# A change to a kernel

A Trainium2 kernel in Tile for eight cores. Each change is traced through the code before it is run; then its result is given, and at the end why.

## The inputs

From the reference program:

~~~python
kernel_name = 'mk_macaron_d2_jaxref_r8_775653'
~~~

The reference program's inputs, by name, type and shape, before any split over the cores:

~~~text
L0_attn_x: bfloat16 [8, 512, 128]
L0_attn_w_qkv: bfloat16 [128, 3072]
L0_attn_w_out: bfloat16 [1024, 128]
L0_attn_b_out: bfloat16 [128]
L0_attn_ln_gamma: bfloat16 [128]
L0_attn_ln_beta: bfloat16 [128]
L0_ffn_gate_w: bfloat16 [8, 128]
L0_ffn_w_up: bfloat16 [8, 256, 128]
L0_ffn_w_down: bfloat16 [8, 128, 256]
L0_ffn_expert_bias: bfloat16 [8]
L1_attn_W_qkv: bfloat16 [128, 3072]
L1_attn_b_qkv: bfloat16 [3072]
L1_attn_W_out: bfloat16 [1024, 128]
L1_attn_b_out: bfloat16 [128]
L1_ffn_router_w: bfloat16 [8, 128]
L1_ffn_wg: bfloat16 [8, 128, 512]
L1_ffn_wu: bfloat16 [8, 128, 512]
L1_ffn_wd: bfloat16 [8, 512, 128]
~~~

## The kernel

This version passes the check below.

~~~python
from contextlib import contextmanager
import numpy as np
import ml_dtypes
import concourse.bass as bass
from concourse import mybir
F32 = mybir.dt.float32
F16 = mybir.dt.float16
I32 = mybir.dt.int32
BF = mybir.dt.bfloat16
AF = mybir.ActivationFunctionType
OP = mybir.AluOpType
GROUPS = [list(range(8))]
CHUNKS0 = [(0, 2), (2, 2)]
CHUNKS1 = [(0, 2), (2, 2)]
AX = ("core_a", "core_b", "hbm")
PS = bass.MemoryType.PSUM
LNSET = "natural_log_exp_and_others"
def input_shard_spec():
    return {"L0_attn_x": (AX, None, None)}
def _consts():
    p = np.arange(128)
    c = np.arange(128)
    cols = []
    for dh in (32, 64):
        w = 8 if dh == 32 else 16
        sel = np.zeros((128, 4, 32))
        for i in range(32 // w):
            sel[:, i, i * w:(i + 1) * w] = 1.0
        cols.append(sel.reshape(128, -1))
        bs = np.zeros((128, 4, 128))
        for b4 in range(4):
            if dh == 32:
                bs[(c // 32) * 32 + b4 * 8, b4, c] = 1.0
            else:
                bs[(2 * (b4 % 2) + c // 64) * 32 + (b4 // 2) * 16, b4, c] = 1.0
        cols.append(bs.reshape(128, -1))
    bf = np.concatenate(cols, 1).astype(ml_dtypes.bfloat16)
    jsel = (p[:, None] // 8 == np.arange(16)[None, :]).astype(np.float32)
    jidx = (p[:, None] // 8).astype(np.float32)
    par = (p[:, None] // 32 % 2 == np.arange(2)[None, :]).astype(np.float32)
    f = np.concatenate([np.eye(128), jsel, jidx, par, jidx * 16.0 ** -np.arange(9)[None, :]], 1).astype(np.float32)
    hf = np.zeros((128, 8, 128))
    for e in range(8):
        hf[e, e, :] = 1.0
    return np.eye(128).astype(ml_dtypes.bfloat16), bf, f, np.eye(128).astype(np.float16), hf.reshape(128, -1)[0:8].astype(np.float16)
def kernel(tc, ins, outs):
    from contextlib import ExitStack
    with ExitStack() as es:
        _Kernel(tc, ins, outs, es).run()
class _Kernel:
    def __init__(self, tc, ins, outs, es):
        self.tc, self.nc, self.ins, self.outs = tc, tc.nc, ins, outs
        nc = tc.nc
        es.enter_context(nc.allow_low_precision(reason="bf16 operands"))
        pool = lambda name, bufs, **k: es.enter_context(tc.tile_pool(name=name, bufs=bufs, **k))
        self.cst = pool("cst", 1)
        self.wts = pool("wts", 1)
        self.act = pool("act", 1)
        self.wk = pool("wk", 2)
        self.big = pool("big", 1)
        self.phase = 0
        self.ps_g = pool("ps_g", 2, space=PS)
    @contextmanager
    def psum_pairs(self):
        self.phase += 1
        with self.tc.tile_pool(name="psA%d" % self.phase, bufs=1, space=PS, reuse_waits="tile") as p:
            self.dbl = [p.tile([128, 2, 512], F32, name="dbl%d" % i) for i in range(2)]
            self.one = [p.tile([128, 512], F32, name="one%d" % i) for i in range(2)]
            yield
    @contextmanager
    def psum_singles(self):
        self.phase += 1
        with self.tc.tile_pool(name="psB%d" % self.phase, bufs=1, space=PS, reuse_waits="tile") as p:
            self.sng = [p.tile([128, 512], F32, name="sng%d" % i) for i in range(6)]
            yield
    def bank(self, i):
        return self.dbl[i // 2][:, i % 2, :] if i < 4 else self.one[i - 4][:]
    def load(self):
        nc, ins, wts, cst = self.nc, self.ins, self.wts, self.cst
        S, G, V = nc.sync, nc.gpsimd, nc.vector
        nc.scalar.preload_act_table_set(LNSET)
        self.zero = cst.tile([128, 512], BF, name="zero")
        V.memset(self.zero[:], 0.0)
        x_bf = self.act.tile([128, 4, 128], BF, name="x_bf")
        S.dma_start(out=x_bf[:], in_=ins["L0_attn_x"][0].rearrange("(p t) d -> p t d", t=4))
        idn, bfc, fc, hid, hsel = _consts()
        hid_d = nc.inline_tensor(hid, name="chid")
        hsel_d = nc.inline_tensor(hsel, name="chsel")
        id_d = nc.inline_tensor(idn, name="cid")
        cb_d = nc.inline_tensor(bfc, name="cbf")
        cf_d = nc.inline_tensor(fc, name="cf32")
        idt = cst.tile([128, 128], BF, name="idt")
        S.dma_start(out=idt[:], in_=id_d[:])
        self.identb = idt[:]
        hidt = cst.tile([128, 128], F16, name="hidt")
        self.identh = hidt[:]
        sel8 = cst.tile([8, 8, 128], F16, name="sel8")
        self.sel8 = sel8[:]
        g0_n = wts.tile([8, 128], BF, name="g0_n")
        S.dma_start(out=g0_n[:], in_=ins["L0_ffn_gate_w"][:, :])
        S.dma_start(out=hidt[:], in_=hid_d[:])
        S.dma_start(out=sel8[:].rearrange("p e c -> p (e c)"), in_=hsel_d[:])
        nat = self.big.tile([128, 2, 2048], BF, name="nat", tag="Vt")
        up_n = nat[:, 0, :].rearrange("p (e c d) -> p e c d", e=8, c=2)
        S.dma_start(out=up_n, in_=ins["L0_ffn_w_up"].rearrange("e (p c) d -> p e c d", c=2))
        dn_n = nat[:, 1, :].rearrange("p (e h) -> p e h", e=8)
        S.dma_start(out=dn_n, in_=ins["L0_ffn_w_down"].rearrange("e d h -> d e h"))
        g1_n = wts.tile([8, 128], BF, name="g1_n")
        S.dma_start(out=g1_n[:], in_=ins["L1_ffn_router_w"][:, :])
        def bload(name, n):
            t = wts.tile([128, n], BF, name="b_" + name)
            G.dma_start(out=t[:], in_=ins[name][:].unsqueeze(0).to_broadcast([128, n]))
            return t
        self.ebias = bload("L0_ffn_expert_bias", 8)
        self.b0out = bload("L0_attn_b_out", 128)
        self.lng = bload("L0_attn_ln_gamma", 128)
        self.lnb = bload("L0_attn_ln_beta", 128)
        self.b1out = bload("L1_attn_b_out", 128)
        self.wqkv0 = wts.tile([128, 3072], BF, name="wqkv0")
        S.dma_start(out=self.wqkv0[:], in_=ins["L0_attn_w_qkv"][:, :])
        nb, nf = bfc.shape[1], fc.shape[1]
        cb = cst.tile([128, nb], BF, name="cb")
        cf = cst.tile([128, nf], F32, name="cf")
        S.dma_start(out=cb[:], in_=cb_d[:])
        S.dma_start(out=cf[:], in_=cf_d[:])
        o = 0
        self.sel, self.bsel = {}, {}
        for dh in (32, 64):
            self.sel[dh] = cb[:, o:o + 128].rearrange("p (b c) -> p b c", b=4)
            o += 128
            self.bsel[dh] = cb[:, o:o + 512].rearrange("p (b c) -> p b c", b=4)
            o += 512
        self.identf = cf[:, 0:128]
        self.jsel, self.jidx, self.hmask = cf[:, 128:144], cf[:, 144:145], cf[:, 145:147]
        self.jpow = cf[:, 147:156]
        self.wo0 = wts.tile([128, 8, 128], BF, name="wo0")
        S.dma_start(out=self.wo0[:], in_=ins["L0_attn_w_out"].rearrange("(b p) d -> p b d", p=128))
        self.wg = wts.tile([128, 8, 512], BF, name="wg")
        self.wu = wts.tile([128, 8, 512], BF, name="wu")
        self.wd = wts.tile([128, 8, 4, 128], BF, name="wd")
        S.dma_start(out=self.wg[:], in_=ins["L1_ffn_wg"].rearrange("e d f -> d e f"))
        S.dma_start(out=self.wu[:], in_=ins["L1_ffn_wu"].rearrange("e d f -> d e f"))
        S.dma_start(out=self.wd[:], in_=ins["L1_ffn_wd"].rearrange("e (p c) d -> p e c d", c=4))
        self.wqkv1 = wts.tile([128, 3072], BF, name="wqkv1")
        S.dma_start(out=self.wqkv1[:], in_=ins["L1_attn_W_qkv"][:, :])
        self.wo1 = wts.tile([128, 8, 128], BF, name="wo1")
        S.dma_start(out=self.wo1[:], in_=ins["L1_attn_W_out"].rearrange("(b p) d -> p b d", p=128))
        bqk = wts.tile([128, 16], BF, name="bqk")
        G.dma_start(out=bqk[:], in_=ins["L1_attn_b_qkv"][0:2048].rearrange("(b p) -> p b", p=128), allow_slow_non_contiguous=True)
        self.bqkf = wts.tile([128, 16], F32, name="bqkf")
        G.tensor_copy(out=self.bqkf[:], in_=bqk[:])
        self.bv = wts.tile([128, 1024], BF, name="bv")
        G.dma_start(out=self.bv[:], in_=ins["L1_attn_b_qkv"][2048:3072].unsqueeze(0).to_broadcast([128, 1024]))
        self.epst = cst.tile([128, 2], F32, name="epst")
        V.memset(self.epst[:, 0:1], 1e-5)
        V.memset(self.epst[:, 1:2], 1e-6)
        self.jsel16 = cst.tile([128, 16], F16, name="jsel16")
        G.tensor_copy(out=self.jsel16[:], in_=self.jsel)
        self.X = self.act.tile([128, 4, 128], F32, name="X")
        self.x_bf = x_bf
        self._w = (g0_n, g1_n, up_n, dn_n)
    def warm(self, n, bank):
        for _ in range(n):
            self.nc.tensor.matmul(bank, lhsT=self.zero[:, 0:128], rhs=self.zero[:], start=True, stop=True)
    def prep_gate(self, i):
        pt = self.ps_g.tile([128, 8], BF, name="ptg", tag="g")
        self.nc.tensor.transpose(pt[:], self._w[i][:], self.identb[0:8, 0:8])
        t = self.wts.tile([128, 8], BF, name="g%dT" % i)
        self.nc.vector.tensor_copy(out=t[:], in_=pt[:])
        self.gT.append(t)
    def prep_weights(self):
        nc, T, wts = self.nc, self.nc.tensor, self.wts
        up_n, dn_n = self._w[2:]
        self.upT = wts.tile([128, 16, 128], BF, name="upT")
        self.dnT = wts.tile([128, 16, 128], BF, name="dnT")
        for i in range(2):
            pt = self.ps_g.tile([128, 8, 128], BF, name="pt8", tag="g")
            for k in range(8):
                b = 8 * i + k
                T.transpose(pt[:, k, :], up_n[:, b // 2, b % 2, :], self.identb)
            (nc.scalar.copy if i else nc.vector.tensor_copy)(out=self.upT[:, 8 * i:8 * i + 8, :], in_=pt[:])
            self.warm(2, self.dbl[i][:, 0, :])
        for i in range(2):
            pt = self.ps_g.tile([128, 8, 128], BF, name="pt8", tag="g")
            for k in range(8):
                b = 8 * i + k
                T.transpose(pt[:, k, :], dn_n[:, b // 2, (b % 2)::2], self.identb)
            (nc.scalar.copy if i else nc.vector.tensor_copy)(out=self.dnT[:, 8 * i:8 * i + 8, :], in_=pt[:])
            self.warm(2, self.dbl[i][:, 0, :])
    def rsqrt(self, out, var, nt, eps):
        V, wk = self.nc.vector, self.wk
        v = wk.tile([128, 4], F32, name="nv", tag="nv")
        g = wk.tile([128, 4], I32, name="ng", tag="ng")
        y = wk.tile([128, 4], F32, name="ny", tag="ny")
        a = wk.tile([128, 4], F32, name="na", tag="na")
        v, g, y, a = v[:, 0:nt], g[:, 0:nt], y[:, 0:nt], a[:, 0:nt]
        V.tensor_scalar_add(out=v, in0=var, scalar1=eps)
        V.tensor_scalar(out=g, in0=v.bitcast(I32), scalar1=1, scalar2=None, op0=OP.logical_shift_right)
        V.tensor_scalar(out=y.bitcast(I32), in0=g, scalar1=-1, scalar2=0x5F3759DF, op0=OP.mult, op1=OP.add)
        for i in range(2):
            V.tensor_tensor(out=a, in0=y, in1=y, op=OP.mult)
            V.scalar_tensor_tensor(out=a, in0=a, scalar=-0.5, in1=v, op0=OP.mult, op1=OP.mult)
            V.scalar_tensor_tensor(out=out if i == 1 else y, in0=a, scalar=1.5, in1=y, op0=OP.add, op1=OP.mult)
    def stats(self, src, nt, epscol, newton=False):
        nc, V, A, wk = self.nc, self.nc.vector, self.nc.scalar, self.wk
        st = wk.tile([128, 4, 6], F32, name="st", tag="st", bufs=4)
        mv = wk.tile([128, 4, 2], F32, name="mv", tag="mv", bufs=4)
        for t in range(nt):
            V.bn_stats(out=st[:, t, :], in_=src[:, t, :])
        for t in range(nt):
            V.bn_aggr(out=mv[:, t, :], in_=st[:, t, :])
        rs = wk.tile([128, 4], F32, name="rs", tag="rs", bufs=4)
        yield
        if newton:
            self.rsqrt(rs[:, 0:nt], mv[:, 0:nt, 1], nt, (1e-5, 1e-6)[epscol])
        else:
            yield
            A.activation(rs[:, 0:nt], mv[:, 0:nt, 1], AF.Ln, bias=self.epst[:, epscol:epscol + 1])
            self.last_exp = A.activation(rs[:, 0:nt], rs[:, 0:nt], AF.Exp, scale=-0.5)
        return mv, rs
    def ln_slots(self, t0, nt, xhT, newton):
        nc, V, T, wk = self.nc, self.nc.vector, self.nc.tensor, self.wk
        X = self.X
        mv, rs = yield from self.stats(X[:, t0:t0 + nt, :], nt, 0, newton)
        if not newton:
            yield
        xh = wk.tile([128, 4, 128], BF, name="xh", tag="xh")
        for t in range(nt):
            V.tensor_scalar(out=xh[:, t, :], in0=X[:, t0 + t, :], scalar1=mv[:, t, 0:1], scalar2=rs[:, t:t + 1], op0=OP.subtract, op1=OP.mult)
        yield 2
        pt = self.ps_g.tile([128, 4, 128], BF, name="ptx", tag="g")
        for t in range(nt):
            T.transpose(pt[:, t, :], xh[:, t, :], self.identb)
        V.tensor_copy(out=xhT[:, t0:t0 + nt, :], in_=pt[:, 0:nt, :])
    def layernorm(self, t0, nt, xhT, src=None, newton=False):
        nc, V, T, wk = self.nc, self.nc.vector, self.nc.tensor, self.wk
        src = self.X if src is None else src
        g = self.stats(src[:, t0:t0 + nt, :], nt, 0, newton)
        while True:
            try:
                next(g)
            except StopIteration as e:
                mv, rs = e.value
                break
        xh = wk.tile([128, 4, 128], BF, name="xh", tag="xh")
        pt = self.ps_g.tile([128, 4, 128], BF, name="ptx", tag="g")
        for t in range(nt):
            V.tensor_scalar(out=xh[:, t, :], in0=src[:, t0 + t, :], scalar1=mv[:, t, 0:1], scalar2=rs[:, t:t + 1], op0=OP.subtract, op1=OP.mult)
            T.transpose(pt[:, t, :], xh[:, t, :], self.identb)
        V.tensor_copy(out=xhT[:, t0:t0 + nt, :], in_=pt[:, 0:nt, :])
    def new_xhT(self):
        return self.wk.tile([128, 4, 128], BF, name="xhT", tag="xhT", bufs=3)
    def logits(self, xhT, t0, nt, g):
        pl = self.ps_g.tile([128, 4, 8], F32, name="pl", tag="g")
        for t in range(nt):
            self.nc.tensor.matmul(pl[:, t, :], lhsT=xhT[:, t0 + t, :], rhs=g[:], start=True, stop=True)
        return pl[:, 0:nt, :]
    def l0_gate(self, pl, nt, tanh=False):
        nc, V, A, wk = self.nc, self.nc.vector, self.nc.scalar, self.wk
        sc = wk.tile([128, nt, 8], F32, name="sc", tag="sc%d" % nt)
        if tanh:
            A.activation(sc[:], pl, AF.Tanh, scale=0.5)
            V.tensor_scalar(out=sc[:], in0=sc[:], scalar1=0.5, scalar2=0.5, op0=OP.mult, op1=OP.add)
        else:
            A.activation(sc[:], pl, AF.Exp, scale=-1.0)
            yield
            V.tensor_scalar_add(out=sc[:], in0=sc[:], scalar1=1.0)
            V.reciprocal(out=sc[:], in_=sc[:])
        bi = wk.tile([128, nt, 8], F32, name="bi", tag="bi%d" % nt)
        V.tensor_tensor(out=bi[:], in0=sc[:], in1=self.ebias[:].unsqueeze(1).to_broadcast([128, nt, 8]), op=OP.add)
        m8 = wk.tile([128, nt, 8], F32, name="m8", tag="m8%d" % nt)
        for t in range(nt):
            V.max(out=m8[:, t, :], in_=bi[:, t, :])
        V.tensor_tensor(out=bi[:], in0=bi[:], in1=m8[:, :, 1:2].to_broadcast([128, nt, 8]), op=OP.is_ge)
        return bi, sc
    def l0_ffn_all(self):
        nc, V, A, T, G, wk = self.nc, self.nc.vector, self.nc.scalar, self.nc.tensor, self.nc.gpsimd, self.wk
        X = self.X
        xhT = self.new_xhT()
        self.warm(12, self.dbl[0][:, 0, :])
        self.gT = []
        self.prep_gate(0)
        self.layernorm(0, 4, xhT, self.x_bf)
        gate = self.l0_gate(self.logits(xhT, 0, 4, self.gT[0]), 4)
        next(gate)
        try:
            next(gate)
        except StopIteration as e:
            bi, sc = e.value
        self.prep_weights()
        G.tensor_copy(out=X[:], in_=self.x_bf[:])
        w16 = wk.tile([128, 4, 8], F16, name="w16", tag="w16")
        V.tensor_tensor(out=w16[:], in0=bi[:], in1=sc[:], op=OP.mult)
        pw = self.ps_g.tile([8, 4, 128], F16, name="pw0", tag="g")
        for t in range(4):
            T.transpose(pw[:, t, :], w16[:, t, :], self.identh)
        wT = wk.tile([8, 512], F16, name="wT", tag="wT")
        V.tensor_copy(out=wT[:], in_=pw[:].rearrange("p t c -> p (t c)"))
        xr = xhT[:].rearrange("p t c -> p (t c)")
        po = self.one[0][:].rearrange("p (t c) -> p t c", t=4)
        T.matmul(self.one[0][:], lhsT=self.zero[:, 0:128], rhs=self.zero[:], start=True, stop=False)
        hs = []
        def down(e):
            for t in range(4):
                for hc in range(2):
                    T.matmul(po[:, t, :], lhsT=hs[e][:, hc, t * 128:(t + 1) * 128], rhs=self.dnT[:, 2 * e + hc, :], start=False, stop=(e == 7 and t == 3 and hc == 1))
        for e in range(8):
            wb = self.ps_g.tile([128, 512], F32, name="wb", tag="g")
            T.matmul(wb[:], lhsT=self.sel8[:, e, :], rhs=wT[:], start=True, stop=True)
            xe = wk.tile([128, 512], BF, name="xe", tag="xe", bufs=3)
            V.tensor_tensor(out=xe[:], in0=xr, in1=wb[:], op=OP.mult)
            ph = self.dbl[e % 2][:]
            for hc in range(2):
                T.matmul(ph[:, hc, :], lhsT=self.upT[:, 2 * e + hc, :], rhs=xe[:], start=True, stop=True)
            r = wk.tile([128, 2, 512], BF, name="r", tag="r", bufs=3)
            A.activation(r[:], ph, AF.Relu)
            h = wk.tile([128, 2, 512], BF, name="h", tag="h", bufs=8)
            for hc in range(2):
                if hc == 1 and e % 2 == 1:
                    A.activation(h[:, hc, :], r[:, hc, :], AF.Square)
                else:
                    V.tensor_tensor(out=h[:, hc, :], in0=r[:, hc, :], in1=r[:, hc, :], op=OP.mult)
            hs.append(h)
            if e > 1:
                down(e - 2)
        down(6)
        down(7)
        for c in range(2):
            V.scalar_tensor_tensor(out=X[:, 2 * c:2 * c + 2, :], in0=po[:, 2 * c:2 * c + 2, :], scalar=0.5, in1=X[:, 2 * c:2 * c + 2, :], op0=OP.mult, op1=OP.add)
    def l0_ffn(self, t0, nt, exposed):
        nc, V, A, T, G, wk = self.nc, self.nc.vector, self.nc.scalar, self.nc.tensor, self.nc.gpsimd, self.wk
        X, W = self.X, nt * 128
        xhT = self.new_xhT()
        yield from self.ln_slots(t0, nt, xhT, exposed)
        yield
        xr = xhT[:, t0:t0 + nt, :].rearrange("p t c -> p (t c)")
        n = 2 // nt
        ps, hs = {}, {}
        def up(k):
            if exposed:
                ps[k] = self.sng[(0, 5)[k % 2]][:]
            else:
                ps[k] = self.ps_g.tile([128, 512], F32, name="ph", tag="g")[:]
            for i in range(2 * n):
                T.matmul(ps[k][:, i * W:(i + 1) * W], lhsT=self.upT[:, 2 * n * k + i, :], rhs=xr, start=True, stop=True)
        def relu(k):
            r = wk.tile([128, 512], BF, name="r", tag="r", bufs=3)
            if exposed and k % 2 == 1:
                A.activation(r[:], ps[k], AF.Relu)
            else:
                V.tensor_scalar_max(out=r[:], in0=ps[k], scalar1=0.0)
            hs[k] = wk.tile([128, 512], BF, name="h", tag="h", bufs=8)
            (V if exposed else G).tensor_tensor(out=hs[k][:], in0=r[:], in1=r[:], op=OP.mult)
        def down(k):
            po = self.ps_g.tile([128, 2, 128], F32, name="po", tag="g")
            for i in range(n):
                for t in range(nt):
                    for hc in range(2):
                        o = (2 * i + hc) * W + t * 128
                        T.matmul(po[:, i * nt + t, :], lhsT=hs[k][:, o:o + 128], rhs=self.dnT[:, 2 * (n * k + i) + hc, :], start=(hc == 0), stop=(hc == 1))
            for i in range(n):
                for t in range(nt):
                    V.scalar_tensor_tensor(out=X[:, t0 + t, :], in0=po[:, i * nt + t, :], scalar=cw[:, t, n * k + i:n * k + i + 1], in1=X[:, t0 + t, :], op0=OP.mult, op1=OP.add)
        pl = self.logits(xhT, t0, nt, self.gT[0])
        if exposed:
            up(0)
            up(1)
        yield
        bi, sc = yield from self.l0_gate(pl, nt, exposed)
        V.tensor_tensor(out=bi[:], in0=bi[:], in1=sc[:], op=OP.mult)
        cw = wk.tile([128, 2, 8], F32, name="cw", tag="cw")
        V.scalar_tensor_tensor(out=cw[:, 0:nt], in0=bi[:], scalar=0.5, in1=bi[:], op0=OP.mult, op1=OP.mult)
        N = 8 // n
        lag = 1 if exposed else 2
        for k in range(N + lag):
            if k < N:
                if not exposed:
                    up(k)
                relu(k)
                if exposed and k + 2 < N:
                    up(k + 2)
            if k >= lag:
                down(k - lag)
            yield
            if not exposed and k % 3 == 2:
                yield
    def attention(self, xhT, wqkv, wo, dh, bias, tail):
        nc, V, A, T, G, wk, big = self.nc, self.nc.vector, self.nc.scalar, self.nc.tensor, self.nc.gpsimd, self.wk, self.big
        xr = xhT[:].rearrange("p t c -> p (t c)")
        scale = dh ** -0.5
        QT, KT = [None] * 8, [None] * 8
        Vt = big.tile([128, 4, 1024], BF, name="Vt", tag="Vt")
        bqkf, bv = self.bqkf, self.bv
        def qk(which, b, act=False):
            lst = (QT, KT)[which]
            pq = self.ps_g.tile([128, 512], F32, name="pq", tag="g")
            T.matmul(pq[:], lhsT=wqkv[:, which * 1024 + b * 128: which * 1024 + (b + 1) * 128], rhs=xr, start=True, stop=True)
            if which == 0 and dh == 32:
                lst[b] = []
                for par in range(2):
                    t = big.tile([128, 512], BF, name="qm%d" % par, tag="qm%d_%d" % (par, b))
                    if act and par:
                        A.activation(t[:], pq[:], AF.Copy, scale=self.hmask[:, par:par + 1])
                    else:
                        V.tensor_scalar(out=t[:], in0=pq[:], scalar1=self.hmask[:, par:par + 1], scalar2=None, op0=OP.mult)
                    lst[b].append(t)
                return
            t = big.tile([128, 512], BF, name="qk%d" % which, tag="q%s_%d" % ("m0" if which == 0 else "k", b))
            bcol = bqkf[:, which * 8 + b: which * 8 + b + 1]
            if act:
                if bias:
                    A.activation(t[:], pq[:], AF.Identity, bias=bcol)
                else:
                    A.copy(out=t[:], in_=pq[:])
            elif bias:
                V.tensor_scalar(out=t[:], in0=pq[:], scalar1=bcol, scalar2=None, op0=OP.add)
            else:
                V.tensor_copy(out=t[:], in_=pq[:])
            lst[b] = t
        def vv(half, t):
            pv = self.ps_g.tile([128, 512], F32, name="pv", tag="g")
            T.matmul(pv[:], lhsT=xhT[:, t, :], rhs=wqkv[:, 2048 + half * 512: 2048 + (half + 1) * 512], start=True, stop=True)
            dst = Vt[:, t, half * 512:(half + 1) * 512]
            if bias:
                V.tensor_tensor(out=dst, in0=pv[:], in1=bv[:, half * 512:(half + 1) * 512], op=OP.add)
            else:
                V.tensor_copy(out=dst, in_=pv[:])
        avs, ats = {}, [[] for _ in self.chunks]
        ns = [0]
        def S(b, kts, jp, c):
            t0, nt = self.chunks[c]
            s = self.dbl[ns[0] % 2][:].rearrange("p i (k q) -> p i k q", q=nt * 128)
            ns[0] += 1
            for n, kt in enumerate(kts):
                for i in range(2):
                    q = QT[b] if dh == 64 else QT[b][jp]
                    T.matmul(s[:, i, n, :], lhsT=KT[b][i * 64:(i + 1) * 64, kt * 128:(kt + 1) * 128], rhs=q[i * 64:(i + 1) * 64, t0 * 128:(t0 + nt) * 128], start=True, stop=True)
            return s
        def EXP(s):
            e = wk.tile([128, 1024], BF, name="e", tag="e", bufs=6)
            e = e[:].rearrange("p (i k q) -> p i k q", i=2, q=s.shape[3])
            A.activation(e, s, AF.Exp, scale=scale)
            return e
        def AV(b, kts, get, W):
            pav = self.one[0][:, 0:W]
            for kt in kts:
                for j in range(128 // dh):
                    T.matmul(pav[j * dh:(j + 1) * dh, :], lhsT=Vt[:, kt, b * 128 + j * dh: b * 128 + (j + 1) * dh], rhs=get(j, kt), start=(kt == 0), stop=(kt == 3))
            if kts[-1] == 3:
                av = big.tile([128, W], BF, name="av", tag="av%d" % (b % 4), bufs=2)
                V.tensor_copy(out=av[:], in_=pav)
                avs[b % 4] = av
        def SUMS(col, kts, get, first, last, W):
            sums = self.one[1][:, 0:W]
            for n, kt in enumerate(kts):
                for j in range(4):
                    T.matmul(sums[j * 32:(j + 1) * 32, :], lhsT=self.sel[dh][:, col, :], rhs=get(j, kt), start=(first and n == 0), stop=(last and n == len(kts) - 1))
        def seg_end(grp, c):
            final = (grp, c) == (1, len(self.chunks) - 1)
            t0, nt = self.chunks[c]
            W = nt * 128
            avl = list(avs[b4] for b4 in range(4))
            if not final:
                yield
            sums = self.one[1][:, 0:W]
            rc = wk.tile([128, W], F32, name="rc", tag="rc")
            A.activation(rc[:], sums, AF.Ln)
            rcb = wk.tile([128, W], BF, name="rcb", tag="rcb")
            self.last_exp = A.activation(rcb[:], rc[:], AF.Exp, scale=-1.0)
            def scale_av(b4s):
                for p in range(0, len(b4s), 2):
                    pb = self.ps_g.tile([128, 2, 256], F32, name="pb", tag="g")
                    for i, b4 in enumerate(b4s[p:p + 2]):
                        T.matmul(pb[:, i, 0:W], lhsT=self.bsel[dh][:, b4, :], rhs=rcb[:], start=True, stop=True)
                    for i, b4 in enumerate(b4s[p:p + 2]):
                        a = big.tile([128, W], BF, name="at", tag="at%d_%d" % (c, grp * 4 + b4))
                        V.tensor_tensor(out=a[:], in0=avl[b4][:], in1=pb[:, i, 0:W], op=OP.mult)
                        ats[c].append(a)
            def out_mm(py, bs):
                for b in bs:
                    for t in range(nt):
                        T.matmul(py[:, t * 128:(t + 1) * 128], lhsT=ats[c][b][:, t * 128:(t + 1) * 128], rhs=wo[:, b, :], start=False, stop=(b == 7 and t == nt - 1))
            if final:
                py = self.sng[0][:, 0:W]
                T.matmul(py, lhsT=self.zero[:, 0:128], rhs=self.zero[:, 0:W], start=True, stop=False)
                out_mm(py, range(4))
                yield
                scale_av((0, 1, 2, 3))
                yield
                out_mm(py, range(4, 8))
            else:
                yield
                scale_av((0, 1))
                yield
                scale_av((2, 3))
                if grp == 0:
                    return
                yield
                py = self.ps_g.tile([128, W], F32, name="py", tag="g")[:]
                T.matmul(py, lhsT=self.zero[:, 0:128], rhs=self.zero[:, 0:W], start=True, stop=False)
                for b in range(0, 8, 2):
                    out_mm(py, (b, b + 1))
                    yield
            yield from tail(c, py.rearrange("p (t c) -> p t c", t=nt))
        steps = []
        es = []
        order = [(grp, c) for c in range(len(self.chunks)) for grp in range(2)]
        if dh == 64:
            order.sort()
        for grp, c in order:
            t0, nt = self.chunks[c]
            W = nt * 128
            kgroups = [(0, 1), (2, 3)] if nt == 2 else [(0, 1, 2, 3)]
            ng = len(kgroups)
            at = lambda n, i, kt, nt=nt: es[n + kt // 2 if nt == 2 else n][:, i, kt % 2 if nt == 2 else kt, :]
            if True:
                fin = lambda grp=grp, c=c: tasks.append(seg_end(grp, c))
                for b4 in range(4):
                    b = grp * 4 + b4
                    for g, kts in enumerate(kgroups):
                        if dh == 32:
                            for jp in range(2):
                                n = len(steps)
                                post = []
                                if jp == 1:
                                    get = lambda j, kt, n=n, nt=nt: es[n - 1 + j % 2][:, j // 2, kt % 2 if nt == 2 else kt, :]
                                    post.append(lambda b=b, kts=kts, get=get, W=W: AV(b, kts, get, W))
                                    post.append(lambda b4=b4, kts=kts, get=get, W=W: SUMS(b4, kts, get, b4 == 0 and kts[0] == 0, b4 == 3 and kts[-1] == 3, W))
                                    if b4 == 3 and g == ng - 1:
                                        post.append(fin)
                                steps.append(((b, kts, jp, c), post))
                        else:
                            n = len(steps)
                            post = []
                            if g == ng - 1:
                                get = lambda j, kt, n=n, ng=ng, at=at: at(n - ng + 1, j, kt)
                                post.append(lambda b=b, get=get, W=W: AV(b, range(4), get, W))
                                if b4 % 2 == 1:
                                    get4 = lambda j, kt, n=n, ng=ng, at=at: at(n - ng + 1 - ng * (1 - j // 2), j % 2, kt)
                                    post.append(lambda b4=b4, get4=get4, W=W: SUMS(b4 // 2, range(4), get4, b4 == 1, b4 == 3, W))
                                if b4 == 3:
                                    post.append(fin)
                            steps.append(((b, kts, 0, c), post))
        Q, K = (lambda b: qk(0, b)), (lambda b: qk(1, b))
        if dh == 32:
            extra = {0: [lambda: Q(1), lambda: K(1)], 1: [lambda: vv(0, 2), lambda: vv(0, 3)]}
            rest = [f for b in range(2, 8) for f in ((lambda b=b: Q(b)), (lambda b=b: K(b)))]
            rest = rest[:6] + [lambda t=t: vv(1, t) for t in range(4)] + rest[6:]
            for n, f in zip((2, 3, 4, 5, 6, 7, 8, 9, 11, 13, 15, 16, 18, 20, 22, 24), rest):
                extra.setdefault(n, []).append(f)
        else:
            extra = {0: [lambda: vv(0, 2), lambda: vv(0, 3)], 1: [lambda: Q(2), lambda: K(2)], 3: [lambda: Q(3), lambda: K(3)]}
            rest = [f for b in range(4, 8) for f in ((lambda b=b: Q(b)), (lambda b=b: K(b)))]
            rest = rest[:2] + [lambda t=t: vv(1, t) for t in range(4)] + rest[2:]
            for n, f in enumerate(rest):
                extra.setdefault(5 + n, []).append(f)
        qk(0, 0, act=True)
        qk(1, 0, act=True)
        tasks = []
        def slot():
            while tasks:
                try:
                    next(tasks[-1])
                    return
                except StopIteration:
                    tasks.pop()
        sq = [S(*steps[0][0]), S(*steps[1][0])]
        vv(0, 0)
        vv(0, 1)
        if dh == 64:
            Q(1)
            qk(1, 1, act=True)
        with self.manual():
            for i, (args, post) in enumerate(steps):
                es.append(EXP(sq[i]))
                if i + 2 < len(steps):
                    sq.append(S(*steps[i + 2][0]))
                early = dh == 32 and i < 3
                if early:
                    for f in post:
                        f()
                for f in extra.get(i, []):
                    f()
                slot()
                if not early:
                    for f in post:
                        f()
        return tasks
    def manual(self):
        E = mybir.EngineType
        return self.tc.manual_schedule(engines={E.PE, E.Activation, E.DVE})
    def exposed(self, tasks, xhT, pools):
        def chain():
            yield from tasks[-1]
            if len(ub) == 2:
                yield next(self.search)
        (t0, nt), = self.chunks[:-1]
        self.os = [self.big.tile([128, 4, 128], BF, name="o1", tag="o1", bufs=8) for _ in range(8)]
        g = chain()
        ub = (4,) if len(pools) == 16 else (4, 5)
        D = self.dense(xhT, t0, nt, (2, 3), ub, 1)
        with self.manual():
            next(g)
            for t in tasks[:-1][::-1]:
                for n, _ in enumerate(t):
                    if n in (1, 3):
                        next(g)
            del tasks[:-1]
            D.gg(0)
            D.gg(1)
            for k in range(len(ub)):
                D.uu(k)
            k, n = 0, 1
            while k < 16:
                try:
                    n = next(g)
                except StopIteration:
                    n = 16
                for _ in range(1 if n is None else n):
                    if k >= 16:
                        break
                    D.silu(k)
                    D.mult(k, pool=k in pools)
                    if k >= 7 and k % 2 == 1:
                        D.evac((k - 7) // 2)
                    if k + 2 < 16:
                        D.gg(k + 2)
                    if k + len(ub) < 16:
                        D.uu(k + len(ub))
                    if k >= 6 and k % 2 == 0:
                        D.down((k - 6) // 2, 0)
                        D.down((k - 6) // 2, 1)
                    k += 1
            for e in range(5, 8):
                D.down(e, 0)
                D.down(e, 1)
                next(g, None)
                D.evac(e)
            for _ in g:
                pass
    def bc(self, t, nt=2):
        return t[:].unsqueeze(1).to_broadcast([128, nt, 128])
    def l1_gate(self, t0, nt, xhT, w, wsend, tanh):
        nc, V, A, T, G, wk = self.nc, self.nc.vector, self.nc.scalar, self.nc.tensor, self.nc.gpsimd, self.wk
        pl = self.logits(xhT, t0, nt, self.gT[1])
        yield
        tl = lambda name, w, d=F32: wk.tile([128, 4, w], d, name=name, tag=name)[:, 0:nt]
        lm = tl("lm", 16)
        V.tensor_copy(out=lm[:, :, 0:8], in_=pl)
        for t in range(nt):
            V.max(out=lm[:, t, 8:16], in_=lm[:, t, 0:8])
        ex = tl("ex", 16)
        V.tensor_tensor(out=ex, in0=lm, in1=lm[:, :, 8:9].to_broadcast([128, nt, 16]), op=OP.subtract)
        if tanh:
            en = tl("en", 16)
            yield
            A.activation(en, ex, AF.Tanh, scale=0.5)
            yield
            V.tensor_scalar(out=ex, in0=en, scalar1=-1.0, scalar2=1.0, op0=OP.mult, op1=OP.add)
            V.reciprocal(out=ex, in_=ex)
            V.scalar_tensor_tensor(out=ex, in0=en, scalar=1.0, in1=ex, op0=OP.add, op1=OP.mult)
        else:
            self.last_exp = A.activation(ex, ex, AF.Exp)
        mask = tl("mask", 8)
        V.tensor_tensor(out=mask, in0=lm[:, :, 0:8], in1=lm[:, :, 9:10].to_broadcast([128, nt, 8]), op=OP.is_ge)
        z = tl("z", 1)
        V.tensor_reduce(out=z[:, :, 0], in_=ex[:, :, 0:8], axis=mybir.AxisListType.X, op=OP.add)
        V.tensor_tensor(out=mask, in0=mask, in1=ex[:, :, 0:8], op=OP.mult)
        den = tl("den", 1)
        V.scalar_tensor_tensor(out=den, in0=z, scalar=1e-6, in1=ex[:, :, 8:9], op0=OP.mult, op1=OP.add)
        V.tensor_tensor(out=den, in0=den, in1=ex[:, :, 9:10], op=OP.add)
        V.reciprocal(out=den, in_=den)
        V.tensor_tensor(out=w[:, t0:t0 + nt, :], in0=mask, in1=den.to_broadcast([128, nt, 8]), op=OP.mult)
        yield
        wrep = wk.tile([128, 4, 16, 8], F32, name="wrep", tag="wrep")
        pw = self.ps_g.tile([128, 4, 128], F32, name="pw", tag="g")
        for t in range(nt):
            V.tensor_copy(out=wrep[:, t], in_=w[:, t0 + t, :].unsqueeze(1).to_broadcast([128, 16, 8]))
        yield
        for t in range(nt):
            T.transpose(pw[:, t, :], wrep[:, t, :, :].rearrange("p j e -> p (j e)"), self.identf)
        V.tensor_copy(out=wsend[:, t0 * 128:(t0 + nt) * 128], in_=pw[:, 0:nt].rearrange("p t c -> p (t c)"))
    def dense(self, xhT, t0, nt, gb, ub, db=None):
        V, A, T, G, wk, big = self.nc.vector, self.nc.scalar, self.nc.tensor, self.nc.gpsimd, self.wk, self.big
        W = nt * 128
        F = 512 // W
        per = 4 // F
        xr = xhT[:, t0:t0 + nt, :].rearrange("p t c -> p (t c)")
        hs, pos = {}, {}
        def mm(k, bank, wt):
            b = bank[:].rearrange("p (f q) -> p f q", f=F)
            for i in range(F):
                T.matmul(b[:, i, :], lhsT=wt[:, k // per, F * (k % per) + i::4], rhs=xr, start=True, stop=True)
        class D:
            steps = 8 * per
            gg = staticmethod(lambda k: mm(k, self.sng[gb[k % len(gb)]], self.wg))
            uu = staticmethod(lambda k: mm(k, self.sng[ub[k % len(ub)]], self.wu))
            @staticmethod
            def silu(k):
                hs[k] = (wk.tile([128, 512], BF, name="sg", tag="sg", bufs=4), wk.tile([128, 512], BF, name="h1", tag="h1", bufs=10))
                A.activation(hs[k][0][:], self.sng[gb[k % len(gb)]][:], AF.Silu)
            @staticmethod
            def mult(k, pool=False):
                sg, h = hs[k]
                ubk = self.sng[ub[k % len(ub)]]
                if pool:
                    u = wk.tile([128, 512], BF, name="u", tag="xe", bufs=3)
                    A.copy(out=u[:], in_=ubk[:])
                    G.tensor_tensor(out=h[:], in0=sg[:], in1=u[:], op=OP.mult)
                else:
                    V.tensor_tensor(out=h[:], in0=sg[:], in1=ubk[:], op=OP.mult)
            @staticmethod
            def down(e, t):
                if t == 0 and db is not None:
                    pos[e] = self.sng[db][:, e % 2 * 256:e % 2 * 256 + W].rearrange("p (t c) -> p t c", t=nt)
                elif t == 0:
                    pos[e] = self.ps_g.tile([128, nt, 128], F32, name="po", tag="g")[:]
                for f in range(4):
                    o = (f % F) * W + t * 128
                    T.matmul(pos[e][:, t, :], lhsT=hs[per * e + f // F][1][:, o:o + 128], rhs=self.wd[:, e, f, :], start=(f == 0), stop=(f == 3))
            @staticmethod
            def evac(e):
                A.copy(out=self.os[e][:, t0:t0 + nt, :], in_=pos[e])
            @staticmethod
            def finish(e):
                for t in range(nt):
                    D.down(e, t)
                D.evac(e)
        return D
    def set_search(self, w, wsend, tag, gate):
        nc, tc, V, A, T, G, wk, big, act = self.nc, self.tc, self.nc.vector, self.nc.scalar, self.nc.tensor, self.nc.gpsimd, self.wk, self.big, self.act
        E = mybir.EngineType
        vals = act.tile([128, 512], F32, name="vals" + tag)
        def search():
            step = 1.0 / 16
            lom = wk.tile([128, 1], F32, name="lom", tag="lom")
            V.memset(lom[:], -step)
            cand = wk.tile([128, 1], F32, name="cand", tag="cand")
            V.tensor_scalar(out=cand[:], in0=self.jidx, scalar1=step, scalar2=None, op0=OP.mult)
            base = wk.tile([128, 1], F32, name="base", tag="base")
            V.tensor_scalar(out=base[:], in0=self.jidx, scalar1=step / 16, scalar2=-step, op0=OP.mult, op1=OP.add)
            yield
            for r in range(6):
                nstep = step / 16
                msk = wk.tile([128, 512], BF, name="msk", tag="msk")
                cnt = wk.tile([128, 1], F16, name="cnt", tag="cnt")
                V.tensor_scalar(out=msk[:], in0=vals[:], scalar1=cand[:], scalar2=None, op0=OP.is_ge, op1=OP.add, accum_out=cnt[:])
                pj = self.ps_g.tile([128, 16], F32, name="pj", tag="g")[:]
                if r > 0:
                    base = next_base()
                yield
                T.matmul(pj, lhsT=cnt[:].to_broadcast([128, 128]), rhs=self.jsel16[:], start=True, stop=True)
                yield
                ind = wk.tile([128, 16], F32, name="ind", tag="ind")
                m = wk.tile([128, 1], F32, name="m", tag="m")
                V.tensor_scalar(out=ind[:], in0=pj, scalar1=639.5, scalar2=None, op0=OP.is_ge, op1=OP.add, accum_out=m[:])
                if r < 5:
                    cand = wk.tile([128, 1], F32, name="cand", tag="cand")
                    V.scalar_tensor_tensor(out=cand[:], in0=m[:], scalar=step, in1=base[:], op0=OP.mult, op1=OP.add)
                    def next_base(r=r, m=m, step=step, nstep=nstep, old=lom):
                        nonlocal lom
                        lom2 = wk.tile([128, 1], F32, name="lom", tag="lom")
                        G.tensor_scalar(out=lom2[:], in0=m[:], scalar1=step, scalar2=-nstep, op0=OP.mult, op1=OP.add)
                        lom = wk.tile([128, 1], F32, name="lom3", tag="lom3", bufs=3)
                        G.tensor_tensor(out=lom[:], in0=lom2[:], in1=old[:], op=OP.add)
                        base = wk.tile([128, 1], F32, name="base", tag="base")
                        G.tensor_tensor(out=base[:], in0=self.jpow[:, r + 3:r + 4], in1=lom[:], op=OP.add)
                        return base
                else:
                    lo = wk.tile([128, 1], F32, name="lo", tag="lo")
                    V.scalar_tensor_tensor(out=lo[:], in0=m[:], scalar=step, in1=lom[:], op0=OP.mult, op1=OP.add)
                    thr = act.tile([128, 8, 1], F32, name="thr" + tag)
                    with tc.collective(replica_groups=GROUPS, shared_outs=[thr[:]], sems=1) as cc:
                        inc = cc.remote_dma_broadcast_einops(thr[:], lo[:], remote_sem=cc.sems[0], repeat="R p c -> S p R c")
                        cc.wait_inc(cc.sems[0], inc, acquire=[thr[:]])
                    self.thr = thr
                step = nstep
        def slots():
            yield from gate()
            next(sg_)
            with tc.collective(replica_groups=GROUPS, shared_outs=[vals[:]], sems=1) as cc:
                inc = cc.remote_dma_broadcast_einops(vals[:], wsend[:], remote_sem=cc.sems[0], rearrange="R (j S) f -> S (j R) f", sizes={"S": 8, "R": 8, "j": 16})
                cc.wait_inc(cc.sems[0], inc, acquire=[vals[:]])
            yield
            yield from sg_
        sg_ = search()
        self.search = slots()
    def dense_search(self, xhT, w, pools, out):
        nc, tc, V, A, T, G, wk, big, act = self.nc, self.tc, self.nc.vector, self.nc.scalar, self.nc.tensor, self.nc.gpsimd, self.wk, self.big, self.act
        sg2 = self.search
        t0, nt = self.chunks[-1]
        D = self.dense(xhT, t0, nt, (2, 3), (4, 5, 0))
        with self.manual():
            next(sg2)
            D.gg(0)
            D.uu(0)
            next(sg2)
            D.gg(1)
            D.uu(1)
            if nt == 2:
                for k in range(16):
                    D.silu(k)
                    if k + 2 < 16:
                        D.gg(k + 2)
                    if k >= 3:
                        D.down((k - 3) // 2, (k - 3) % 2)
                    if k + 2 < 16:
                        D.uu(k + 2)
                    D.mult(k, pool=k in pools)
                    if k >= 6 and k % 2 == 0:
                        D.evac((k - 6) // 2)
                    next(sg2, None)
                for j in range(13, 16):
                    D.down(j // 2, j % 2)
                    if j == 13:
                        D.evac(5)
                        D.evac(6)
                    if j == 15:
                        D.evac(7)
            else:
                for k in range(8):
                    D.silu(k)
                    if k + 2 < 8:
                        D.gg(k + 2)
                        D.uu(k + 2)
                    if k >= 2:
                        D.down(k - 2, 0)
                    D.mult(k, pool=k in (4, 6, 7))
                    if k >= 3:
                        D.evac(k - 3)
                    if k >= 3:
                        next(sg_, None)
                for e in (6, 7):
                    D.down(e, 0)
                    next(sg_, None)
                for e in (5, 6, 7):
                    D.evac(e)
            for _ in sg2:
                pass
            cw = wk.tile([128, 4, 8], F32, name="cwm", tag="cwm")
            V.tensor_tensor(out=cw[:], in0=w[:], in1=self.thr[:].rearrange("p r c -> p c r").to_broadcast([128, 4, 8]), op=OP.is_ge)
            V.scalar_tensor_tensor(out=cw[:], in0=cw[:], scalar=0.5, in1=w[:], op0=OP.mult, op1=OP.mult)
            pcs = (self.sng[1], self.sng[0])
            for t in range(4):
                c = t // 2
                pc = pcs[c]
                if t % 2 == 0:
                    T.matmul(pc[:, 0:256], lhsT=self.zero[:, 0:128], rhs=self.zero[:, 0:256], start=True, stop=False)
                for e in range(8):
                    dg = wk.tile([128, 128], BF, name="dg", tag="dg", bufs=12)
                    if e in (3, 6) or (e == 1 and t == 0):
                        A.activation(dg[:], self.identb, AF.Copy, scale=cw[:, t, e:e + 1])
                    elif e == 7 and t < 3 or e == 5 and t == 1:
                        G.tensor_scalar(out=dg[:], in0=self.identb, scalar1=cw[:, t, e:e + 1], scalar2=None, op0=OP.mult)
                    else:
                        V.tensor_scalar(out=dg[:], in0=self.identb, scalar1=cw[:, t, e:e + 1], scalar2=None, op0=OP.mult)
                    T.matmul(pc[:, t % 2 * 128:(t % 2 + 1) * 128], lhsT=dg[:], rhs=self.os[e][:, t, :], start=False, stop=(e == 7 and t % 2 == 1))
                if t % 2 == 1:
                    V.tensor_tensor(out=out[c], in0=self.X[:, 2 * c:2 * c + 2, :], in1=pc[:, 0:256].rearrange("p (t c) -> p t c", t=2), op=OP.add)
            if out[0].dtype == F32:
                nc.scalar.preload_act_table_set(LNSET)
    def run(self):
        nc, tc, V, A, T, G, wk, act = self.nc, self.tc, self.nc.vector, self.nc.scalar, self.nc.tensor, self.nc.gpsimd, self.wk, self.act
        X = self.X if hasattr(self, "X") else None
        self.load()
        self.chunks = CHUNKS0
        X = self.X
        w = act.tile([128, 4, 8], F32, name="w0")
        wsend = act.tile([128, 512], F32, name="wsend0")
        xa, xd = self.new_xhT(), self.new_xhT()
        def tail0(c, py):
            t0, nt = self.chunks[c]
            final = c == len(self.chunks) - 1
            y = wk.tile([128, 2, 128], F32, name="y", tag="y")
            V.tensor_tensor(out=y[:, 0:nt], in0=py, in1=self.bc(self.b0out, nt), op=OP.add)
            mv, rs = yield from self.stats(y, nt, 1, final)
            for t in range(nt):
                V.scalar_tensor_tensor(out=y[:, t, :], in0=y[:, t, :], scalar=mv[:, t, 0:1], in1=self.lng[:], op0=OP.subtract, op1=OP.mult)
            yield 2
            for t in range(nt):
                V.scalar_tensor_tensor(out=X[:, t0 + t, :], in0=y[:, t, :], scalar=rs[:, t:t + 1], in1=X[:, t0 + t, :], op0=OP.mult, op1=OP.add)
            yield from self.l0_ffn(t0, nt, final)
            yield from self.ln_slots(t0, nt, xd, final)
            yield
        with self.psum_pairs():
            self.l0_ffn_all()
            self.prep_gate(1)
            self.warm(8, self.dbl[0][:, 0, :])
            self.warm(8, self.dbl[1][:, 0, :])
            self.layernorm(0, 4, xa)
            for c in range(2):
                G.tensor_tensor(out=X[:, 2 * c:2 * c + 2, :], in0=X[:, 2 * c:2 * c + 2, :], in1=self.bc(self.lnb), op=OP.add)
            tasks = self.attention(xa, self.wqkv0, self.wo0, 32, False, tail0)
        with self.psum_singles():
            self.set_search(w, wsend, "0", lambda: self.l1_gate(0, 4, xd, w, wsend, True))
            self.exposed(tasks, xd, range(16))
            self.dense_search(xd, w, (0, 1, 3, 5, 7, 9, 11, 13), [X[:, 2 * c:2 * c + 2, :] for c in range(2)])
        xb = self.new_xhT()
        xf = self.new_xhT()
        w1 = act.tile([128, 4, 8], F32, name="w1")
        wsend1 = act.tile([128, 512], F32, name="wsend1")
        def tail1(c, py):
            t0, nt = self.chunks[c]
            V.tensor_tensor(out=X[:, t0:t0 + nt, :], in0=X[:, t0:t0 + nt, :], in1=py, op=OP.add)
            final = c == len(self.chunks) - 1
            yield from self.ln_slots(t0, nt, xf, final)
            yield
            if final:
                yield from self.l1_gate(0, 4, xf, w1, wsend1, True)
        self.chunks = CHUNKS1
        with self.psum_pairs():
            self.warm(8, self.dbl[0][:, 0, :])
            self.warm(8, self.dbl[1][:, 0, :])
            self.layernorm(0, 4, xb)
            for c in range(2):
                G.tensor_tensor(out=X[:, 2 * c:2 * c + 2, :], in0=X[:, 2 * c:2 * c + 2, :], in1=self.bc(self.b1out), op=OP.add)
            tasks = self.attention(xb, self.wqkv1, self.wo1, 64, True, tail1)
        with self.psum_singles():
            self.set_search(w1, wsend1, "1", lambda: iter(()))
            self.exposed(tasks, xf, [k for k in range(16) if k not in (7, 10, 13, 15)])
            self.xo = [act.tile([128, 2, 128], BF, name="xo%d" % c) for c in range(2)]
            self.dense_search(xf, w1, (3, 6, 9, 12), [t[:] for t in self.xo])
        every = [act.tile([128, 8, 256], BF, name="every%d" % c) for c in range(2)]
        with tc.collective(replica_groups=GROUPS, shared_outs=[t[:] for t in every], sems=2) as cc:
            incs = [cc.remote_dma_broadcast_einops(every[c][:], self.xo[c][:].rearrange("p t d -> p (t d)"), remote_sem=cc.sems[c], repeat="R p f -> S p R f") for c in range(2)]
            for c in range(2):
                cc.wait_inc(cc.sems[c], incs[c], acquire=[every[c][:]])
        for c in range(2):
            nc.sync.dma_start(out=self.outs[0].rearrange("r (p t) d -> p r t d", t=4)[:, :, 2 * c:2 * c + 2, :], in_=every[c][:].rearrange("p r (t d) -> p r t d", t=2))
~~~

## The check

Each version is built for the chip and then run in the instruction-level simulator with its race detector on. The run must end, and the outputs must be finite and agree with the reference within bounds. A version can fail by a data race, a semaphore race, a deadlock, NaN or inf, wrong values, a read of memory that it has not written, or a refusal by the build. The simulator fills memory that was never written with NaN and refuses most reads of bytes that still belong to an earlier tile. Tile gives a tile its slot at its first write; tiles of one tag take their slots in the order in which the code first writes them, while other ready work may be reordered; a deadlock over slots is found when the kernel is built. The race detector takes semaphore waits and drains, with what follows from them, as order. Queue order serves between TensorE's matmuls and transposes, except in the row-tile case below; on another engine it does not order a compute instruction's write after an earlier compute instruction's read, whatever the distance. It also counts as data races, when nothing orders them, two engines on one PSUM bank and 32-partition quadrant, reads included; two matmuls from different row tiles of one tiling mode into one bank and quadrant; and two Pool instructions in which different Q7 cores both read or both write the same 16 partitions, the cores being counted from each operand's start partition. A wait on an engine's compute instruction covers its earlier compute instructions. Most reads of SBUF or PSUM bytes last written under another tensor's name are refused, padding included.

## Change 1, to the kernel above

~~~diff
--- before.py
+++ after.py
@@ -847,7 +847,7 @@
                 if t % 2 == 0:
                     T.matmul(pc[:, 0:256], lhsT=self.zero[:, 0:128], rhs=self.zero[:, 0:256], start=True, stop=False)
                 for e in range(8):
-                    dg = wk.tile([128, 128], BF, name="dg", tag="dg", bufs=12)
+                    dg = wk.tile([128, 128], BF, name="dg", tag="dg", bufs=20)
                     if e in (3, 6) or (e == 1 and t == 0):
                         A.activation(dg[:], self.identb, AF.Copy, scale=cw[:, t, e:e + 1])
                     elif e == 7 and t < 3 or e == 5 and t == 1:
@@ -855,7 +855,8 @@
                     else:
                         V.tensor_scalar(out=dg[:], in0=self.identb, scalar1=cw[:, t, e:e + 1], scalar2=None, op0=OP.mult)
                     T.matmul(pc[:, t % 2 * 128:(t % 2 + 1) * 128], lhsT=dg[:], rhs=self.os[e][:, t, :], start=False, stop=(e == 7 and t % 2 == 1))
-                if t % 2 == 1:
+                if t >= 2:
+                    c, pc = t - 2, pcs[t - 2]
                     V.tensor_tensor(out=out[c], in0=self.X[:, 2 * c:2 * c + 2, :], in1=pc[:, 0:256].rearrange("p (t c) -> p t c", t=2), op=OP.add)
             if out[0].dtype == F32:
                 nc.scalar.preload_act_table_set(LNSET)
@@ -909,8 +910,7 @@
                 yield from self.l1_gate(0, 4, xf, w1, wsend1, True)
         self.chunks = CHUNKS1
         with self.psum_pairs():
-            self.warm(8, self.dbl[0][:, 0, :])
-            self.warm(8, self.dbl[1][:, 0, :])
+            self.warm(6, self.dbl[0][:, 0, :])
             self.layernorm(0, 4, xb)
             for c in range(2):
                 G.tensor_tensor(out=X[:, 2 * c:2 * c + 2, :], in0=X[:, 2 * c:2 * c + 2, :], in1=self.bc(self.b1out), op=OP.add)
~~~

### Trace

1. The diff, in order.
 - `dg` goes from `bufs=12` to `bufs=20` in SBUF pool `wk`; a tile is [128,128] BF, 256 B per partition.
 - The output add moves from `t % 2 == 1` to `t >= 2`, with `c, pc = t - 2, pcs[t - 2]`. It touches `sng[1]`, `sng[0]`, `X` and `out`.
 - In layer 1's `psum_pairs`, warming becomes 6 matmuls into `dbl[0][:, 0, :]` and none into `dbl[1]`.

2. Does the added `dg` space fit? Growth is 8 × 256 = 2048 B per partition. The pools stay open throughout, so a total can be formed, each slot padded to 32 B.
 - `cst`: zero 1024, idt 256, hidt 256, sel8 2048, cb 2560, cf 156 × 4 = 624→640, epst 32, jsel16 32. Sum 6848.
 - `wts`: g0_n and g1_n 512, ebias 32, four 256 B biases 1024, wqkv0 and wqkv1 12288, wo0 and wo1 4096, wg, wu, wd 24576, bqk 32, bqkf 64, bv 2048, two gT 64, upT and dnT 8192. Sum 52928.
 - `act`: x_bf 1024, X 2048, w0 and w1 256, wsend0 and wsend1 4096, two vals 4096, two thr 64, two xo 1024, two every 8192. Sum 20800.
 - `big`: Vt (shared with nat) 8192, tags qm0, qm1, qk at eight each 24576, av 4 × 2 × 512 = 4096, at 16 × 512 = 8192, o1 8 × 1024 = 8192. Sum 53248.

3. `wk`, with two slots unless stated.
 - nv, ng, ny, na 256; st 384; mv 128; rs 128; xh 2048; xhT 3072. Running 6016.
 - sc, bi, m8 in widths 4 and 2: 1152; w16 128; wT 2048; xe 3072. Running 12416.
 - r 3 × 2048 = 6144; h 8 × 2048 = 16384; e 6 × 2048 = 12288; cw 128; rc 2048; rcb 1024. Running 50432.
 - lm, ex, en 1536; mask 256; z and den 128; wrep 4096; sg 4096; h1 10240. Running 70784.
 - lom, cand, base 192; lom3 96; lo 64; msk 2048; cnt 64; ind 128; m 64; cwm 256; y 2048. Running 75744.
 - dg was 12 × 256 = 3072, and is now 5120. Sum 78816 before, 80864 after.

4. Totals: 6848 + 52928 + 20800 + 53248 = 133824. Before: 133824 + 78816 = 212640. After: 133824 + 80864 = 214688. The Trainium skill's SBUF page gives 224 KiB active per partition less 16 KiB of descriptor scratch, about 208 KiB, which is 212992 B. The old kernel leaves 352 B; the new one is 1696 B over. The old figure fitting so closely agrees with the passing build. `u` shares tag `xe`, `qk0` shares `qm0_b`, and `nat` shares `Vt`; all three are already counted once. The allocation does not fit.

5. Does the moved add read the right bank? At t=0 and 1, `c`=0 and matmuls fill `sng[1]`; no add is issued. At t=2, `c`=1, so the zeroing matmul and eight products go to `sng[0]`; then `c, pc` become 0 and `sng[1]`, whose group closed at t=1, e=7. At t=3, `c` becomes 1 again and products fill columns 128:256 of `sng[0]`; the add then takes `pcs[1]`. Both outputs are written once, with matching `X` slices. VectorE on `sng[1]` beside TensorE on `sng[0]` uses different banks, so the PSUM collision rule does not apply.

6. Can the later add stall the manual queues? The t=2 VectorE `dg` writes no longer stand behind the first add, and the `dg` slots reused within a layer are freed by TensorE products of t=0 and 1, which never wait on the add. No cycle arises.

7. Does anything need the removed warm writes? The first users of layer 1's `dbl` are the two `S` calls, which write `s[:, i, n, :]` for i=0,1 and n=0,1 with q=256: both whole banks, `start=True`, ahead of `EXP`. Warm results are never read. `dbl[1]` now takes its bank-reuse wait at its first `S` matmul, under the same pool tracking as `one[0]`, which was never warmed there. Nothing is left unwritten.

8. The dataflow edits hold: banks, indices and first writes all agree. The deciding point is space, certain on every schedule because it is met while the pools are laid out: 214688 B wanted against 212992 B. The remaining doubt is a miscounted slot of more than 1696 B. The forecast is a build refusal for lack of SBUF.

Verdict before the run: the build refuses it (chance of passing: 7 in 100).

### Result

The version was refused by the build.

~~~text
ValueError: Not enough space for pool "big" with 52 kb per partition, max_allocated=0 in MemoryType.SB. There was 50.1875 kb per partition left
Pool allocated at kernel.py:65
~~~

## Trying a fix

Step 4 found this shortage. The message's pool "big" is the 53248 B of step 2, 52 kb, against 50.1875 kb left, 51392 B: 1856 B short. `wrep`, written once per layer, needs one 2048 B slot, so dropping its second keeps `bufs=20` for `dg`.

~~~diff
--- before.py
+++ after.py
@@ -673,5 +673,5 @@
         V.tensor_tensor(out=w[:, t0:t0 + nt, :], in0=mask, in1=den.to_broadcast([128, nt, 8]), op=OP.mult)
         yield
-        wrep = wk.tile([128, 4, 16, 8], F32, name="wrep", tag="wrep")
+        wrep = wk.tile([128, 4, 16, 8], F32, name="wrep", tag="wrep", bufs=1)
         pw = self.ps_g.tile([128, 4, 128], F32, name="pw", tag="g")
         for t in range(nt):
~~~

One slot fewer for `wrep` returns 2048 B against a shortage of 1856 B, which leaves 192 B. The new risk is a slot wait: layer 1's `wrep` waits for layer 0's four transposes, whose result `wsend` must be sent before layer 0's threshold exists, so no cycle arises. The moved add and the shortened warming still read as sound by steps 5 to 7; the small margin and their first real run are the remaining doubts. Chance of passing: 90 in 100.

The patched version passed the check.

The run confirms that one `wrep` slot frees enough SBUF with `bufs=20` kept; the patched version was not run on a chip. The patch cures the fault and gives up no part of the change. Each layer takes one `wrep` tile, and layer 1's already follows layer 0's through the threshold and `X`, so the single slot adds no new order. `wT`, taken once, could likewise drop a slot, 1024 B, which no run tested.

## Why change 1 failed

All slots of the open pools must fit one partition together, so the refused pool need not be the one that grew: the growth is in `wk`, while the pool refused is the unchanged one opened after it. The rule comes from the message, with slot sizes from the code. Before the change, twelve `dg` slots left 192 B spare.

On a chip. The build refuses this version, so no program exists and nothing reaches a chip.

The trace in hindsight. Steps 2 to 4 decided it. Step 4 is false in "The old kernel leaves 352 B; the new one is 1696 B over." The message gives 192 B spare and 1856 B over. Step 8 repeats the error in "214688 B wanted against 212992 B": by the message the budget for the counted tiles is 212832 B.

Every tile size and subtotal of steps 2 and 3 recounts correctly. The 160 B gap therefore lies outside the printed tiles, and no printed line shows its source.

The result settles the doubt about a miscounted slot. Steps 5 and 6, on the moved add, hold. In step 7, "The first users of layer 1's `dbl` are the two `S` calls" is false for `dbl[0]`, which the kept `self.warm(6, self.dbl[0][:, 0, :])` writes first; it is true of `dbl[1]`. The conclusion that nothing is left unwritten stands, since the `S` matmuls write both whole tiles before `EXP` reads them. The patched version keeps both edits and passed.

To carry over. When a change raises `bufs`, adds a tag or widens a tile in a pool of a nearly full SBUF, add up every open pool in bytes and compare the growth with the spare bytes; the refusal may name a later, unchanged pool.
